# A change to a kernel

A Trainium2 kernel in raw Bass. Each change is traced through the code before it is run; then its result is given, and at the end why.

## The inputs

From the reference program:

~~~python
kernel_name = 'mk_adaln_ffn_d1_seqx_r4_ede8f9'
_drawn_inputs = setup_inputs
def setup_inputs(seed: int=0):
    np.random.seed(seed)
    _w = jnp.asarray
    def _rec_inputs():
        import jax
        import jax.numpy as jnp
        _rk = jax.random.key(seed)
        x = -0.000125 + 0.9999 * jax.random.normal(jax.random.fold_in(_rk, 1), (32, 256, 256), jnp.float32)
        _lenS = 256 - jax.random.randint(jax.random.fold_in(_rk, 7), (32,), 0, max(1, 256 // 4) + 1, jnp.int32)
        _lenS2 = 256 - jax.random.randint(jax.random.fold_in(_rk, 8), (32,), 0, max(1, 256 // 4) + 1, jnp.int32)
        cond_1024 = 0.00513981 + 1.0024 * jax.random.normal(jax.random.fold_in(_rk, 11), (32, 256), jnp.float32)
        return (x, cond_1024)
    x, cond_1024 = _rec_inputs()
    def _L0_cond_setup():
        import jax, jax.numpy as jnp
        import numpy as np
        IN_FEATURES = 256
        OUT_FEATURES = 256
        BATCH = 32
        SEQ = 256
        EPS = 1e-08
        key = jax.random.key(seed)
        k1, k2, k3 = jax.random.split(key, 3)
        Efou = jax.random.normal(k1, (BATCH, SEQ, IN_FEATURES), dtype=jnp.float32)
        y = jax.random.normal(k2, (BATCH, IN_FEATURES), dtype=jnp.float32)
        weight = jax.random.normal(k3, (IN_FEATURES, OUT_FEATURES), dtype=jnp.float32)
        return {'Efou': Efou, 'y': y, 'weight': weight}
    _L0_cond_all = _L0_cond_setup()
    _L0_cond_in = {k: v for k, v in _L0_cond_all.items() if k in ('weight',)}
    del _L0_cond_all
    def _L0_ffn_setup():
        import jax, jax.numpy as jnp
        import numpy as np
        B, S, D = (4, 512, 256)
        EXP = 4
        H = EXP * D
        E = 8
        TOP_K = 2
        key = jax.random.key(seed)
        ks = jax.random.split(key, 8)
        scale1 = 1.0 / np.sqrt(D)
        scale2 = 1.0 / np.sqrt(H)
        x = jax.random.normal(ks[0], (B, S, D), dtype=jnp.float32)
        W1 = jax.random.uniform(ks[1], (E, D, H), jnp.float32, -scale1, scale1)
        b1 = jax.random.uniform(ks[2], (E, H), jnp.float32, -scale1, scale1)
        W2 = jax.random.uniform(ks[3], (E, H, D), jnp.float32, -scale2, scale2)
        b2 = jax.random.uniform(ks[4], (E, D), jnp.float32, -scale2, scale2)
        Wr = jax.random.uniform(ks[5], (D, E), jnp.float32, -scale1, scale1)
        br = jax.random.uniform(ks[6], (E,), jnp.float32, -scale1, scale1)
        return {'input_emb': x, 'W1': W1, 'b1': b1, 'W2': W2, 'b2': b2, 'Wr': Wr, 'br': br}
    _L0_ffn_all = _L0_ffn_setup()
    _L0_ffn_in = {k: v for k, v in _L0_ffn_all.items() if k in ('W1', 'b1', 'W2', 'b2', 'Wr', 'br')}
    del _L0_ffn_all
    return {'x': x, 'cond_1024': cond_1024, 'L0_cond_weight': _L0_cond_in['weight'], 'L0_ffn_W1': _L0_ffn_in['W1'], 'L0_ffn_b1': _L0_ffn_in['b1'], 'L0_ffn_W2': _L0_ffn_in['W2'], 'L0_ffn_b2': _L0_ffn_in['b2'], 'L0_ffn_Wr': _L0_ffn_in['Wr'], 'L0_ffn_br': _L0_ffn_in['br']}
def setup_inputs(seed=0):
    import zlib
    import numpy as np
    out = dict(_drawn_inputs(seed))
    spreads = {}
    factors = {'L0_ffn_b1': 5.447, 'L0_ffn_b2': 4.419}
    for name, (base, spread) in spreads.items():
        noise = np.random.default_rng([zlib.crc32(name.encode()), seed]).standard_normal(out[name].shape)
        drawn = base * np.exp(spread * noise) if base else spread * noise
        out[name] = jnp.asarray(drawn.astype(out[name].dtype))
    for name, factor in factors.items():
        out[name] = (out[name] * factor).astype(out[name].dtype)
    return out
~~~

## The kernel

This version passes the check below. Parts that the changes do not touch are left out, as marked.

~~~python
import concourse.bass as bass
from concourse import mybir
from contextlib import ExitStack
def bass_adaln_moe_ffn(
    nc: bass.Bass,
    x: bass.AP,
    xT: bass.AP,
    condT: bass.AP,
    w: bass.AP,
    wT: bass.AP,
    wr: bass.AP,
    br: bass.AP,
# ... lines 13 to 17 left out
):
# ... lines 19 to 24 left out
    AX = mybir.AxisListType
    ds = bass.ds
    P = 128
    T, D = x.shape
    DC = D // P
    B = condT.shape[2]
    S = T // B
    ST = S // P
    NT = T // P
    E = br.shape[0]
    HC = b1.shape[2]
    NQ = experts.shape[1]
    CQ = HC // NQ
    QW = experts.shape[3]
    W1Q = DC * CQ * P
    TOPK = 2
    Q = (out.shape[0] - T) // P
    TB = Q * P
    UNITS = TOPK * T // P
    QB = 2
    TBT = QB * P
    NA = -(-(UNITS - 2 * E) // Q)
    LEFT = UNITS + E - 1 - Q * NA
    MAXB = NA + (LEFT + E) // QB
    NSC = Q * NA + QB * (MAXB - NA)
    MOVED = (Q - QB) * NA
    N_SPARE = -(-(NSC + Q) // Q)
    NHALF = -(-LEFT // QB)
    NJ = -(-T // TB)
# ... lines 54 to 57 left out
    NHP = 3
    NHX = 4
    HP = 2
    U = 8
    XG = 2
    NS = 4
    NX = 4
    NZ = 3
# ... lines 66 to 68 left out
    GT = U * ST
    NG = NT // GT
    HT = NT // 2
# ... lines 72 to 76 left out
    NTG = NT // TG
    HG = NTG // 2
    BG = 512 // P
    NSEG = 3 * E
    NJ1 = T // 2 // TB
    N1 = -(-(TOPK * T // 2 - E * (TB - 1)) // TB)
    NSC1 = N1 * Q
    NB_MIN = NA + -(-(UNITS - Q * NA) // QB)
    ACT_HI = (3, 6, 7)
    TAIL_HI = (0, 3, 6, 7)
    HPT = 3
    LATE_ACT = (8, 9, 12)
# ... lines 89 to 99 stand in the diff
    ctx = ExitStack()
    with ctx:
        def sb(name, shape, dt, stack=ctx):
            return stack.enter_context(nc.sbuf_tensor(name, shape, dt))
        def sem(name):
            return ctx.enter_context(nc.semaphore(name))
# ... lines 106 to 118 left out
        ident_r = sb("ident_r", [P, P], f32r)
# ... lines 120 to 146 left out
        logit = sb("logit", [P, HT, E], f32)
        expo = sb("expo", [P, HT, E], f32)
# ... lines 149 to 155 left out
        prefer = sb("prefer", [P, E], f32)
        chosen = sb("chosen", [P, E, NT], bf16)
        before = sb("before", [P, P], bf16)
        ones_bf = sb("ones_bf", [P, P], bf16)
        ident_bf = sb("ident_bf", [P, P], bf16)
        ones = sb("ones", [P, NSEG], f32)
        carry = sb("carry", [P, E, HT], f32)
        incl = [sb(f"incl{r}", [P, E, HT], f32) for r in range(2)]
# ... lines 164 to 171 left out
        more = sb("more", [P, E, NJ], f32)
        count_e = sb("count_e", [P, E], f32)
        nb_e = sb("nb_e", [P, E], f32)
        full_e = sb("full_e", [P, E], f32)
        full_q = sb("full_q", [P, E], f32)
        ends = sb("ends", [P, NSEG], f32)
        full_from = sb("full_from", [P, E], f32)
# ... lines 179 to 189 left out
        steps = sb("steps", [P, NJ], f32)
        blocks = sb("blocks", [P, MAXB + 1], f32)
        ended = sb("ended", [P, MAXB + 1], f32)
        row_no = sb("row_no", [P, 1], f32)
# ... lines 194 to 236 left out
        hot = sb("hot", [P, TOPK, HT, 2, E, 2], bf16, stage_b)
# ... lines 238 to 248 left out
        psum = ctx.enter_context(nc.psum_tensor("psum", [P, 8, 512], f32))
        bank = [psum[:, i, :] for i in range(8)]
        d_ps, dr_ps = bank[0], bank[1]
        m_ps = [bank[2 + c] for c in range(DC)]
        m_late_ps = [bank[3][:, 0:HB * E], bank[2][:, 0:HB * E]]
        z_ps = [psum[:, (4 + ST * u) % 8:(4 + ST * u) % 8 + ST, 0:ZW] for u in range(NZ)]
        def z_at(b):
            return z_ps[b % NZ if b < HB else (b + 1) % 2]
        side = bank[2]
        rank_ps = side[:, 0:E * HT].rearrange("p (e n) -> p e n", e=E)
# ... lines 259 to 269 stand in the diff
            into = [bank[0], bank[1], side, side][g // BG]
            return into[:, (g % BG) * P:(g % BG + 1) * P]
        def parts_before(g):
            if g == HG - 1:
                return HG
            return min((g // BG + 1) * BG, HG - 1) if g < HG else (g // BG + 1) * BG
        h_ps = [bank[i] for i in range(HPT)]
        y_ps = [bank[NHP + q] for q in range(Q)]
        zt_ps = [bank[NHP + Q + c] for c in range(DC)]
# ... lines 279 to 301 left out
        s_zps = sem("s_zps")
# ... lines 303 to 306 left out
        s_pickc = sem("s_pickc")
        s_pick = sem("s_pick")
        s_exp = sem("s_exp")
# ... lines 310 to 316 left out
        s_block = sem("s_block")
# ... lines 318 to 321 left out
        s_hot = sem("s_hot")
        s_hot2 = sem("s_hot2")
# ... lines 324 to 329 left out
        s_part = sem("s_part")
        s_psb = sem("s_psb")
        s_tab = sem("s_tab")
        s_dec = sem("s_dec")
# ... lines 334 to 337 left out
        s_raw = [sem(f"s_raw{k}") for k in range(NQ)]
        s_whi = sem("s_whi")
        s_wlo = sem("s_wlo")
        s_idxg = sem("s_idxg")
        s_idxp = sem("s_idxp")
        s_get = sem("s_get")
        s_hhi_act = sem("s_hhi_act")
        s_put = sem("s_put")
        s_zt = sem("s_zt")
        s_zhi = sem("s_zhi")
        s_zlo = sem("s_zlo")
        s_rnext = sem("s_rnext")
# ... lines 350 to 371 left out
        def last_of(eng):
            eng.wait_ge(s_blocks, N_BLOCKS)
            return eng.value_load(n_blocks[0:1, 1:2], min_val=NB_MIN - 1 - NA, max_val=MAXB - 1 - NA) + NA
        def row_hot_at(g):
            if g < HG:
                return early_row_hot[g][:]
            return row_hot[(LATE_DVE + LATE_ACT).index(g)][:]
        def is_early(b):
            return isinstance(b, int) and b < N1
        def row_of(b):
            return z_row[b % 2] if is_early(b) else z_row[0]
        def y_at(b):
            return y[b % 2] if isinstance(b, int) and b < N1 - 1 else y[0]
        def rows_here(eng, b, tail=False):
            if tail:
                eng.wait_ge(s_get, b * (16 * QB) + 16 * (QB + MOVED + Q - QB))
            else:
                eng.wait_ge(s_get, (b + 1) * (16 * Q))
        def act_hi(b, c, tail=False):
            if tail:
                return c in TAIL_HI
            return isinstance(b, int) and b < N1 - 1 and c in ACT_HI
        def hhi_act(b, c, tail):
            if tail:
                return b * len(TAIL_HI) + (N1 - 1) * len(ACT_HI) - NA * len(TAIL_HI) + TAIL_HI.index(c) + 1
            return b * len(ACT_HI) + ACT_HI.index(c) + 1
        def expert_of(eng, b):
            if is_early(b):
                eng.wait_ge(s_early, N_EARLY)
                return eng.value_load(early_expert[0:1, b:b + 1], min_val=0, max_val=E - 1)
            if isinstance(b, int):
                eng.wait_ge(s_blocks, N_BLOCKS)
            return eng.value_load(block_expert[0:1, ds(b, 1)], min_val=0, max_val=E - 1)
        def segment_of(eng, b):
            if is_early(b):
                return eng.value_load(early_expert[0:1, b:b + 1], min_val=0, max_val=E - 1)
            return eng.value_load(block_segment[0:1, ds(b, 1)], min_val=0, max_val=NSEG - 1)
        block = ctx.enter_context(nc.Block())
        @block.sync
        def _(sp):
# ... lines 412 to 428 left out
            sp.dma_start(br_rep[:], br.rearrange("(a e) -> a e", a=1).to_broadcast([P, E])).then_inc(s_bias, 16)
# ... lines 430 to 433 left out
            def load_d(i):
# ... lines 435 to 438 left out
                sp.dma_start(d_rep[:, u // U, u % U:u % U + end - first].rearrange("p b z -> p (b z)"),
                             d_rows[first:end, :].rearrange("(a b) z -> a (b z)", a=1)
                             .to_broadcast([P, (end - first) * ZW])).then_inc(s_drep[i], 16)
# ... lines 442 to 460 left out
            sp.dma_start(b2_all[:].rearrange("p e d -> p (e d)"),
                         b2.rearrange("(a e) d -> a (e d)", a=1).to_broadcast([P, E * D])).then_inc(s_expert_bias, 16)
            sp.wait_ge(s_wf, HB * N_FOLD)
            load_weights(0, 1)
            sp.wait_ge(s_xs, B * DC)
# ... lines 466 to 483 left out
        def _(pool):
# ... lines 485 to 488 left out
            pool.memset(ones[:], 1.0).then_inc(s_const, 1)
# ... lines 490 to 501 left out
            pool.iota(prefer[:], pattern=[[-1, E]], base=E, channel_multiplier=0, **exact).then_inc(s_const, 1)
            pool.iota(steps[:], pattern=[[TB, NJ]], base=0, channel_multiplier=0, **exact).then_inc(s_const, 1)
# ... lines 504 to 506 left out
            pool.iota(row_no[:], pattern=[[0, 1]], base=1, channel_multiplier=1, **exact).then_inc(s_const, 1)
# ... lines 508 to 510 left out
            pool.tensor_copy(ident_r[:], ident[:]).then_inc(s_const, 1)
# ... lines 512 to 514 left out
            def x_lo_of(b):
                pool.wait_ge(s_xhi, b + 1)
                pool.tensor_tensor(out=x_lo[b % NX][:], in0=x_s[b % NS][:], in1=x_hi[b % NX][:].bitcast(f32),
                                   op=ALU.subtract).then_inc(s_xlo, 1)
            def router_columns(b):
                if b >= 2:
                    pool.wait_ge(s_zps, b - 1)
                pool.tensor_copy(w_m[b % 2][:, :, :, D:ZW], m_all[:, :, :, b * E:(b + 1) * E]).then_inc(s_wm, 1)
            def folded_weights(b):
                if b >= HB + NW:
                    pool.wait_ge(s_zps, b - NW + 1)
                if b in D_PIECES:
                    pool.wait_ge(s_drep[D_PIECES.index(b)], 16)
# ... lines 528 to 530 left out
                pool.tensor_copy(w_f[b % NW][:, :, D:ZW], m_f32[:, :, b - HB, :]).then_inc(s_wf, 1)
# ... lines 532 to 541 left out
            for b in range(HB, B):
                folded_weights(b)
            def fetch(b, index, rows):
                for q in range(Q):
                    pool.indirect_dma_start(
                        out=row_of(b)[:, q, :], out_offset=None, in_=rows,
                        in_offset=bass.IndirectOffsetOnAxis(ap=index[:, b * Q + q:b * Q + q + 1], axis=0)
                    ).then_inc(s_get, 16)
            def rows_written():
                for g in range(2, NG):
                    pool.wait_ge(s_zst[g], 16)
            def gather(b, tail=False):
                tiles = QB if tail else Q
                pool.tensor_copy(idx_get[:, 0:tiles], idx_all[:, ds(tiles_of(b, tail), tiles)]).then_inc(s_idxg, 1)
                pool.wait_ge(s_spare, Q * 16)
                pool.wait_ge(s_idxg, b - 1)
                for q in range(tiles):
                    pool.indirect_dma_start(
                        out=z_row[0][:, q, :], out_offset=None, in_=z_rows,
                        in_offset=bass.IndirectOffsetOnAxis(ap=idx_get[:, q:q + 1], axis=0)).then_inc(s_get, 16)
            def row_free(b):
                pool.wait_ge(s_zt, b + 1)
                pool.wait_ge(s_rnext, b + 1)
            def y_ready(b, tail=False):
                pool.wait_ge(s_y, tiles_of(b + 1, tail))
                if tail:
                    pool.wait_ge(s_put, b * (16 * QB) + 16 * (Q + MOVED))
# ... lines 569 to 586 left out
            pool.wait_ge(s_idxg, N1 - 1)
            pool.wait_ge(s_idxp, N1 - 1)
            pool.wait_ge(s_zst[0], 16)
            pool.wait_ge(s_zst[1], 16)
            pool.wait_ge(s_idx_early, 1)
            fetch(0, idx_early, z_rows[0:T // 2, :])
            pool.wait_ge(s_get, 16 * Q)
            fetch(1, idx_early, z_rows[0:T // 2, :])
            for b in range(N1):
                row_free(b)
                if b + 2 < N1:
                    pool.wait_ge(s_get, (b + 2) * 16 * Q)
                    fetch(b + 2, idx_early, z_rows[0:T // 2, :])
                if b + 1 == N1:
                    pool.wait_ge(s_idx, 2)
                    rows_written()
                    pool.wait_ge(s_spare, Q * 16)
                    fetch(b + 1, idx_all, z_rows)
# ... lines 605 to 626 left out
            pool.wait_ge(s_put, last * (16 * QB) + 16 * (Q + MOVED))
            pool.tensor_copy(idx_last[:, 0:QB], idx_all[:, ds(tiles_of(last, True), QB)]).then_inc(s_idx_last, 1)
# ... lines 629 to 635 left out
        def _(act):
            act.wait_ge(s_const, 8)
            act.activation(tables[:], zero[:, 0:1], ACT.Sqrt).then_inc(s_tables, 1)
            def x_s_of(b):
                j = b // XG
                if b % XG == 0:
                    act.wait_ge(s_x[j % NXS], (j // NXS + 1) * 16)
                for c in range(DC):
                    act.activation(x_s[b % NS][:, c, :], x_slot(j)[:, c, (b % XG) * S:(b % XG + 1) * S],
                                   ACT.Copy, scale=ys[:, c, b:b + 1]).then_inc(s_xs, 1)
            def x_hi_of(b):
                act.wait_ge(s_xs, (b + 1) * DC)
                act.activation(x_hi[b % NX][:], x_s[b % NS][:], ACT.Copy).then_inc(s_xhi, 1)
            act.wait_ge(s_ys, 1)
            def z_copy(b):
                act.wait_ge(s_zps, b + 1)
                g, u = b // U, b % U
                if b == (NG - 1) * U:
                    act.wait_ge(s_zst[0], 16)
# ... lines 655 to 661 stand in the diff
            for b in range(HB):
                if b >= NS:
                    act.wait_ge(s_xlo, b - NS + 1)
                if b >= 1:
                    x_s_of(b)
                if b > NX:
                    act.wait_ge(s_zps, b - NX)
# ... lines 669 to 672 left out
            act.wait_ge(s_zps, HB - NX)
# ... lines 674 to 682 left out
            def row_hot_of(n):
                act.wait_ge(s_part, HG)
                act.wait_ge(s_away, (n + 1) * TG * TOPK)
                act.activation(row_hot_at(LATE_ACT[n]), away[:], ACT.Relu, bias=ones[:, 0:1],
                               scale=-1.0).then_inc(s_rowhot2, 1)
            def hot_scaled(r, k):
                act.wait_ge(s_hot, 2 * (r + 1))
                act.activation(hot[:, k, :, 1], hot[:, k, :, 0], ACT.Copy, scale=row_no[:, 0:1]).then_inc(s_hot2, 1)
            def partial_of(g):
                act.wait_ge(s_part, parts_before(g))
                act.activation(partial[:, g * P:(g + 1) * P], part_at(g),
                               ACT.Copy, scale=weight_j[:, g:g + 1]).then_inc(s_psb, 1)
            def col_of_of(r, o, a):
                act.wait_ge(s_column, 2 * r + o + 1)
                tiles = slice(0, NT if r else HT)
                act.activation(col_of[:, tiles, a, :, o], by_tile(column[o][:, :, tiles]), ACT.Copy,
                               bias=float(o)).then_inc(s_colof, 1)
            def weights_hi(b, k, seg, fresh):
                act.wait_ge(s_raw[k], seg * 16 + 16)
                if not fresh:
                    act.wait_ge(s_h2, (b - 1) * HC + (k + 1) * CQ)
                act.activation(w_hi[k][:], raw[k][:], ACT.Copy).then_inc(s_whi, 1)
            def z_hi_of(b, fresh, width=TB):
                act.wait_ge(s_zt, b + 1)
                if not fresh:
                    act.wait_ge(s_h1, b * HC)
                for c in range(DC):
                    act.activation(z_hi[:, c, 0:width], zt_ps[c][:, 0:width], ACT.Copy).then_inc(s_zhi, 1)
# ... lines 711 to 713 left out
            def second_half(b, c):
# ... lines 715 to 718 left out
                if (b, c) == (0, 7):
                    act.wait_ge(s_latepick, 3)
                    act.activation(expo[:], logit[:], ACT.Exp).then_inc(s_exp, 1)
# ... lines 722 to 756 left out
            def block_of_act(b, fresh, tail=False, final=False):
                wide = tail or is_early(b)
                width, n_h = (TBT, HPT) if tail else (TB, HP)
# ... lines 760 to 791 left out
                    return
                z_hi_of(b + 1, False, width)
                if wide:
                    weights_hi(b + 1, 1, seg_next, False)
# ... lines 796 to 828 stand in the diff
                block_of_act(b, False)
            last = last_of(act)
            with act.Fori(NA, last) as b:
                block_of_act(b, False, True)
            block_of_act(last, False, True, True)
        @block.vector
        def _(dve):
# ... lines 836 to 845 left out
            def w_m_lo(u):
                for c in range(DC):
                    dve.tensor_tensor(out=w_m[u][:, 1, c, 0:D], in0=w_sb[:, c, :],
                                      in1=w_m[u][:, 0, c, 0:D].bitcast(f32), op=ALU.subtract).then_inc(s_w, 1)
# ... lines 850 to 863 left out
            def router_factors(n):
                some = slice(n * HB, (n + 1) * HB)
                dve.tensor_tensor(out=dwr[:, n], in0=dT[:, :, some].unsqueeze(3).to_broadcast([P, DC, HB, E]),
                                  in1=wr_sb[:].unsqueeze(2).to_broadcast([P, DC, HB, E]), op=ALU.mult).then_inc(s_d, 1)
# ... lines 868 to 871 left out
            for c in range(DC):
                dve.tensor_copy(d_sb[:, c * P:(c + 1) * P], dr_ps[0:B, c * P:(c + 1) * P]).then_inc(s_drow, 1)
            dve.wait_ge(s_m, 1)
            for c in range(DC):
                dve.tensor_copy(m_all[:, 0, c, :], m_ps[c][:, 0:HB * E]).then_inc(s_w, 1)
            dve.wait_ge(s_w, 5 * DC)
            for c in range(DC):
                dve.tensor_tensor(out=m_all[:, 1, c, :], in0=m_ps[c][:, 0:HB * E],
                                  in1=m_all[:, 0, c, :].bitcast(f32), op=ALU.subtract).then_inc(s_w, 1)
            dve.wait_ge(s_w, 6 * DC)
            router_factors(1)
            def late_columns():
                dve.wait_ge(s_m, 2)
# ... lines 885 to 891 stand in the diff
                dve.wait_ge(s_zps, b + 1)
                g, u = b // U, b % U
                if b in D_PIECES:
                    dve.wait_ge(s_drep[D_PIECES.index(b)], 16)
                dve.tensor_tensor(out=z_of_group[g][:, u * ST:(u + 1) * ST, :], in0=z_at(b),
                                  in1=d_rep[:, g % 2, u:u + 1, :].to_broadcast([P, ST, ZW]), op=ALU.mult).then_inc(s_z, 1)
# ... lines 898 to 910 stand in the diff
                prefer_all = prefer[:].unsqueeze(1).to_broadcast([P, width, E])
                def over_e(a):
                    return a[:, 0:width].unsqueeze(2).to_broadcast([P, width, E])
                if n == 1:
                    dve.wait_ge(s_z, min(g + 1, 2) * U)
                    if g == 2:
                        dve.wait_ge(s_zcopy, B - HB)
# ... lines 918 to 921 left out
                    ins = dve.tensor_tensor(out=rest, in0=scores, in1=bias, op=ALU.add)
                else:
                    dve.wait_ge(counted, base + n - 1)
                if n == 2:
                    ins = dve.tensor_reduce(top[:, 0:width], rest, AX.X, ALU.max)
                if n == 3:
# ... lines 928 to 934 stand in the diff
                if n == 6:
                    ins = dve.tensor_tensor(out=first_g, in0=tie, in1=over_e(best), op=ALU.is_equal)
                if n == 7:
                    ins = dve.scalar_tensor_tensor(out=rest, in0=first_g, scalar=FAR, in1=logit_g,
# ... lines 939 to 949 left out
                if n == 13:
                    dve.tensor_tensor(out=chosen_g, in0=tie, in1=first_g, op=ALU.add).then_inc(s_chosen, 1)
                    ins = dve.tensor_copy(second_g, tie)
                if n == 14:
                    dve.wait_ge(s_exp, g + 1)
# ... lines 955 to 966 left out
            def signal(ins, s):
                done[s.name] = done.get(s.name, 0) + 1
                ins.then_inc(s, 1)
            def by_expert(a, n):
                return a.unsqueeze(2).to_broadcast([P, E, n])
            def position(n, r):
# ... lines 973 to 997 left out
                if n == 8:
                    dve.tensor_scalar(over[:, 0], place[:], float(P), None, ALU.is_ge).then_inc(s_place, 1)
                    signal(dve.tensor_scalar(over[:, 1], place[:], float(P), None, ALU.is_lt), s_place)
                    done[s_place.name] += 1
                if n == 9:
                    dve.scalar_tensor_tensor(out=neg_row[:], in0=over[:, 0], scalar=float(P), in1=place[:],
                                             op0=ALU.mult, op1=ALU.subtract).then_inc(s_negrow, 1)
                    signal(dve.scalar_tensor_tensor(out=row[:] if r else row_ps, in0=over[:, 0], scalar=-float(P),
                                                    in1=place[:], op0=ALU.mult, op1=ALU.add), s_place)
                if n in (10, 11):
                    if r:
                        dve.wait_ge(s_part, HG)
                    o = 11 - n
                    dve.tensor_tensor(out=hot[:, :, :, 0, :, o], in0=picks[:, :, half, :],
                                      in1=over[:, 1 - o].unsqueeze(3).to_broadcast([P, TOPK, HT, E]),
                                      op=ALU.mult).then_inc(s_hot, 1)
# ... lines 1014 to 1016 left out
            def row_hot_of(r, g):
                if r:
                    dve.wait_ge(s_part, HG)
                t = (g - r * HG) * TG
                dve.tensor_tensor(out=row_hot_at(g).rearrange("p t k r -> p k t r"),
                                  in0=iota_row[:].unsqueeze(1).unsqueeze(1).to_broadcast([P, TOPK, TG, P]),
                                  in1=(row[:] if r else row_ps)[:, :, t:t + TG].unsqueeze(3).to_broadcast([P, TOPK, TG, P]),
# ... lines 1024 to 1041 stand in the diff
                                         in1=ends[:, 0:E].unsqueeze(1).to_broadcast([P, N1, E]), op=ALU.is_ge), s_block)
                dve.tensor_copy(blocks_to[:, 0:E], ends[:, 0:E]).then_inc(s_early, 1)
                last(s_block)
                signal(dve.tensor_reduce(ended[:, 0:N1], past[:], AX.X, ALU.add), s_block)
# ... lines 1046 to 1056 left out
            def beyond(r, o):
                tiles = slice(0, NT if r else HT)
                n = NT if r else HT
                if r:
                    dve.wait_ge(s_colof, 4)
                dve.wait_ge(s_dec, 1)
                signal(dve.scalar_tensor_tensor(out=column[o][:, :, tiles], in0=col_i[:, :, tiles], scalar=float(o),
                                                in1=by_expert(full_q[:], n), op0=ALU.add, op1=ALU.is_ge), s_block)
# ... lines 1065 to 1077 left out
            def tail_jump(o):
                last(s_block)
                signal(dve.tensor_tensor(out=in_tail, in0=in_tail, in1=by_expert(jump_tail[:], NT), op=ALU.mult), s_block)
            def late_column(o):
                last(s_block)
                dve.tensor_tensor(out=column[o][:], in0=column[o][:], in1=in_tail, op=ALU.add).then_inc(s_column, 1)
            for b in range(HB):
                z_of(b)
# ... lines 1086 to 1092 stand in the diff
            for n in range(1, N_PICK + 1):
                pick_step(n, 1)
# ... lines 1095 to 1114 stand in the diff
                              1.0, None, ALU.add).then_inc(s_colof, 2)
            row_hot_of(0, 7)
            dve.wait_ge(s_colps, 1)
            step(dve.tensor_copy(col_j[:, 0:HG], col_ps[:, 0:HG]), s_colj)
            dve.tensor_tensor(out=col_hot_early[:], in0=iota_col[:, 0:NSC1].unsqueeze(1).to_broadcast([P, HG, NSC1]),
                              in1=col_j[:, 0:HG].unsqueeze(2).to_broadcast([P, HG, NSC1]),
# ... lines 1121 to 1124 left out
            def second_half(n):
# ... lines 1126 to 1162 left out
                if n == 36:
                    last(s_block)
                    dve.tensor_tensor(out=late_e[:], in0=nb_e[:], in1=full_e[:], op=ALU.subtract).then_inc(s_block, 1)
# ... lines 1166 to 1176 left out
                if n == 37:
                    last(s_block)
                    dve.tensor_tensor_scan(given_to[:], ones[:, 0:E], give[:], 0.0, ALU.mult, ALU.add).then_inc(s_block, 1)
# ... lines 1180 to 1197 left out
                if n == 39:
# ... lines 1199 to 1204 left out
                    dve.tensor_scalar(whole_q[:], late_e[:], float(Q), None, ALU.mult).then_inc(s_block, 1)
                    dve.tensor_tensor(out=jump[:], in0=ends[:, E - 1:2 * E - 1], in1=ends[:, 0:E],
                                      op=ALU.subtract).then_inc(s_block, 1)
# ... lines 1208 to 1211 left out
                    dve.tensor_scalar(jump[:], jump[:], float(Q), None, ALU.mult).then_inc(s_block, 1)
# ... lines 1213 to 1248 left out
                if n == 52:
                    signal(dve.tensor_tensor(out=past_late[:], in0=blocks[:].unsqueeze(2).to_broadcast([P, MAXB + 1, NSEG]),
                                             in1=ends[:].unsqueeze(1).to_broadcast([P, MAXB + 1, NSEG]), op=ALU.is_ge), s_block)
                    dve.tensor_copy(blocks_to[:, E:NSEG], ends[:, E:NSEG]).then_inc(s_blocks, 1)
                    dve.tensor_copy(n_blocks[:, 0:1], ends[:, NSEG - 1:NSEG]).then_inc(s_blocks, 1)
# ... lines 1254 to 1285 left out
            def z_lo_of(b, width=TB):
                for c in range(DC):
                    dve.wait_ge(s_zhi, b * DC + c + 1)
                    dve.tensor_tensor(out=z_lo[:, c, 0:width], in0=zt_ps[c][:, 0:width], in1=z_hi[:, c, 0:width].bitcast(f32),
                                      op=ALU.subtract).then_inc(s_zlo, 1)
            def take_weights(b, fresh, tail=False):
# ... lines 1292 to 1296 left out
                dve.tensor_copy(r_next[:, 0:tiles],
                                row_of(b)[:, 0:tiles, ds(e + D, 1)].rearrange("p q a -> p (q a)")).then_inc(s_rnext, 1)
            def y_of(b, counted=s_y, tail=False):
                tiles = QB if tail else Q
                dve.wait_ge(s_b2r, tiles_of(b + 1, tail))
                if tail:
                    dve.wait_ge(s_put, b * (16 * QB) + 16 * (Q + MOVED))
                else:
                    dve.wait_ge(s_put, (b if isinstance(b, int) and b < N1 - 1 else b + 1) * (16 * Q))
                for q in range(tiles):
                    if q < tiles - 1:
                        dve.wait_ge(s_rows_done, b * (tiles - 1) + q + 1 + (NA * (Q - QB) if tail else 0))
# ... lines 1309 to 1317 left out
            def block_of_dve(b, fresh, tail=False, final=False):
                width = TBT if tail else TB
# ... lines 1320 to 1328 left out
                for c in range(HC):
# ... lines 1330 to 1336 left out
                    else:
                        dve.tensor_copy(h_hi[i][:, 0:width], h[c % NHP][:, 0:width]).then_inc(s_hhi, 1 + given)
                        given = 0
                        dve.wait_ge(s_hhi, b * HC + c + 1)
                    dve.tensor_tensor(out=h_lo[i][:, 0:width], in0=h[c % NHP][:, 0:width], in1=h_hi[i][:, 0:width].bitcast(f32),
                                      op=ALU.subtract).then_inc(s_hlo, 1)
# ... lines 1343 to 1374 left out
            dve.wait_ge(s_put, last_block * (16 * QB) + 16 * (Q + MOVED + QB))
            dve.tensor_copy(r_cur[:], r_next[:]).then_inc(s_rcur, 1)
        @block.tensor
        def _(pe):
# ... lines 1379 to 1398 left out
            def project_plain(b, tiles=range(ST)):
                if 0 in tiles:
                    pe.wait_ge(s_xs, (b + 1) * DC)
                    pe.wait_ge(s_wf, (b - HB + 1) * N_FOLD)
                    if b < HB + 2:
                        pe.wait_ge(s_z, (b - HB) * 2 + HB - 2)
                    else:
                        pe.wait_ge(s_zcopy, b - HB - 1)
                for j in tiles:
                    for c in range(DC):
                        ins = pe.matmul(z_at(b)[:, j, :], x_s[b % NS][:, c, j * P:(j + 1) * P], w_f[b % NW][:, c, :],
                                        start=(c == 0), stop=(c == DC - 1))
                if ST - 1 in tiles:
                    ins.then_inc(s_zps, 1)
            def project(b):
# ... lines 1414 to 1417 left out
                if b >= NZ:
                    pe.wait_ge(s_z, b - NZ + 1)
# ... lines 1420 to 1425 left out
                        ins = pe.matmul(zp, x_lo[b % NX][:, c, t], w_m[b % 2][:, 0, c, :], start=False,
                                        stop=(c == DC - 1))
                ins.then_inc(s_zps, 1)
# ... lines 1429 to 1434 stand in the diff
            for b in range(HB):
                project(b)
                if b == NZ - 1:
                    pe.wait_ge(s_d, 7)
                    router_products(1, m_late_ps)
            def parts(r, g):
                if g in LATE_ACT:
                    pe.wait_ge(s_rowhot2, LATE_ACT.index(g) + 1)
                else:
                    pe.wait_ge(s_rowhot, (tuple(range(HG)) + LATE_DVE).index(g) + 1)
                rows = row_hot_at(g)
                if g >= HG + BG:
                    pe.wait_ge(s_psb, HG + BG)
                for t in range(TG):
                    for k in range(TOPK):
                        ins = pe.matmul(part_at(g)[t * JW:(t + 1) * JW, :],
                                        hot[:, k, (g - r * HG) * TG + t].rearrange("p s e o -> p (s e o)"),
                                        rows[:, t, k, :], start=(k == 0), stop=(k == TOPK - 1))
                ins.then_inc(s_part, 1)
            def columns(r):
                pe.wait_ge(s_colof, 4 * (r + 1))
                for g in range(NTG if r else HG):
                    ins = pe.matmul(col_ps[:, g:g + 1],
                                    col_of[:, g * TG:(g + 1) * TG].rearrange("p t s e o -> p (t s e o)"),
                                    ident_bf[:, 0:1], start=True, stop=True)
                ins.then_inc(s_colps, 1)
            def table(r):
                groups, width = (NTG, NSC) if r else (HG, NSC1)
                pe.wait_ge(s_colhot, 1 + 4 * r)
                for g in range(groups):
                    pe.wait_ge(s_psb, g + 1)
# ... lines 1466 to 1479 stand in the diff
                if b == AT_PARTS:
# ... lines 1481 to 1489 stand in the diff
                if (b, c) == (7, 6):
                    pe.wait_ge(s_hot2, 2 * TOPK)
                    for g in range(HG, HG + BG):
                        parts(1, g)
                if (b, c) == (8, 6):
                    for g in range(HG + BG, NTG):
                        parts(1, g)
                if (b, c) == (10, 6):
                    pe.wait_ge(s_psb, NTG)
                    columns(1)
                if (b, c) == (11, 7):
                    table(1)
            def transpose_z(b, tail=False):
                rows_here(pe, b, tail)
                for c in range(DC):
                    for q in range(QB if tail else Q):
                        ins = pe.transpose(zt_ps[c][:, q * P:(q + 1) * P].bitcast(f32r),
                                           row_of(b)[:, q, c * P:(c + 1) * P].bitcast(f32r), ident_r[:])
                ins.then_inc(s_zt, 1)
            def w1(part, c, dc):
                o = dc * CQ * P + (c % CQ) * P
                return part[c // CQ][:, o:o + P]
            def w2(part, c):
                o = W1Q + (c % CQ) * D
                return part[c // CQ][:, o:o + D]
            def first_product(b, c, fresh, tail):
                width, n_h = (TBT, HPT) if tail else (TB, HP)
                if c % CQ == 0:
                    pe.wait_ge(s_wlo, (b + 1) * NQ + c // CQ + 1)
# ... lines 1519 to 1535 left out
            def second_product(b, c, fresh, tail):
                tiles = QB if tail else Q
                pe.wait_ge(s_hlo, b * HC + c + 1)
                if c == 0 and fresh:
                    pe.wait_ge(s_zcopy, B - HB)
# ... lines 1541 to 1556 left out
            def block_of_pe(b, fresh, tail=False, final=False):
# ... lines 1558 to 1564 left out
                    if is_early(b):
                        second_half(b, c)
                if final:
                    last_products(b, lag)
                    return
                for c in range(HC - lag, HC):
# ... lines 1571 to 1576 stand in the diff
                block_of_pe(b, False)
            last = last_of(pe)
            with pe.Fori(NA, last) as b:
                block_of_pe(b, False, True)
            block_of_pe(last, False, True, True)
def kernel(**inputs):
# ... lines 1583 to 1586 left out
    P = 128
    Q = 3
    a = {k: _np.asarray(v) for k, v in inputs.items()}
    x = a["x"]
    B, S, D = x.shape
    w = a["L0_cond_weight"]
    W1, W2 = a["L0_ffn_W1"], a["L0_ffn_W2"]
    E, _, H = W1.shape
    HC, DC, NQ = H // P, D // P, 4
# ... lines 1596 to 1622 left out
~~~

## The check

Each version is built for the chip and then run in the instruction-level simulator with its race detector on. The run must end, and the outputs must be finite and agree with the reference within bounds. A version can fail by a data race, a semaphore race, a deadlock, NaN or inf, wrong values, a read of memory that it has not written, or a refusal by the build. The simulator fills memory that was never written with NaN and refuses most reads of bytes that still belong to an earlier tile.

## Change 1, to the kernel above

~~~diff
--- before.py
+++ after.py
@@ -89,11 +89,10 @@
     LATE_DVE = tuple(g for g in range(HG, NTG) if g not in LATE_ACT)
     HB = B // 2
     AT_RANK = HB + 3
-    AT_PARTS = HB + 11
+    AT_SCALED = (HB + 7, HB + 8)
+    AT_PARTS = HB + 10
+    AT_MORE_PARTS = HB + 12
     AT_COLUMN = HB + 12
-    AT_TABLE = HB + 13
-    AT_LAST_PART = HB + 13
-    AT_WEIGHTS = HB + 13
     INIT = 8
     z_rows = nc.dram_tensor("z_rows", (T + TB, ZW), f32, kind="Internal").ap()
     d_rows = nc.dram_tensor("d_rows", (B, ZW), f32, kind="Internal").ap()
@@ -259,11 +258,14 @@
         total_ps = side[:, E * HT:2 * E * HT].rearrange("p (e n) -> p e n", e=E)
         col_ps, table_ps = side[:, 0:NTG], side[:, NTG:NTG + NSC]
         pick_ps = bank[3].rearrange("p (k n e) -> p k n e", k=4, e=E)
-        prefer_ps, bias_ps, tie_ps, rest_ps = [pick_ps[:, k] for k in range(4)]
+        bias_ps, tie_ps, rest_ps = [pick_ps[:, k] for k in range(3)]
         rank_sum_ps = bank[3][:, 0:HT * E].rearrange("p (n e) -> p n e", e=E)
         over_ps = bank[3][:, HT * E:HT * E + 2 * TOPK * HT].rearrange("p (a k n) -> p a k n", a=2, k=TOPK)
         row_ps = bank[3][:, HT * E + 2 * TOPK * HT:HT * E + 3 * TOPK * HT].rearrange("p (k n) -> p k n", k=TOPK)
         ahead_ps = total_ps.bitcast(i32)
+        logit_ps = side[:, 0:GT * E].rearrange("p (n e) -> p n e", e=E)
+        n_rows = HT * E + 3 * TOPK * HT
+        count_ps, full_ps = bank[3][:, n_rows:n_rows + E], bank[3][:, n_rows + E:n_rows + 2 * E]
         def part_at(g):
             if g == HG - 1:
                 return bank[3][:, 0:P]
@@ -655,7 +657,7 @@
                 act.activation(z_of_group[g][:, u * ST:(u + 1) * ST, :], z_at(b), ACT.Copy).then_inc(s_zcopy, 1)
             def exps(g):
                 act.wait_ge(s_pick, g * N_PICK + 3)
-                act.activation(expo[:, 0:GT], logit[:, 0:GT], ACT.Exp).then_inc(s_exp, 1)
+                act.activation(expo[:, 0:GT], logit_ps, ACT.Exp).then_inc(s_exp, 1)
             x_s_of(0)
             act.wait_ge(s_v, 1)
             act.activation(root[:], v[:], ACT.Sqrt).then_inc(s_root, 1)
@@ -796,33 +798,33 @@
             for b in range(HB, HB + NS - 1):
                 act.wait_ge(s_zps, b - NS + 1)
                 x_s_of(b)
-            for b in range(HB, B):
-                if b == AT_LAST_PART:
-                    for g in range(BG, HG - 1):
-                        partial_of(g)
+            for b in range(HB, B - NZ):
                 z_copy(b)
-                if b == AT_LAST_PART:
-                    partial_of(HG - 1)
-                if b == AT_WEIGHTS:
-                    act.wait_ge(s_part, HG)
-                    expert_of(act, 0)
-                    seg_first = segment_of(act, 0)
-                    weights_hi(0, 0, seg_first, True)
-                    weights_hi(0, 1, seg_first, True)
+                if b in AT_SCALED:
+                    hot_scaled(0, AT_SCALED.index(b))
                 if b == AT_PARTS:
                     for g in range(BG):
                         partial_of(g)
-                if b + NS - 1 < B:
-                    act.wait_ge(s_zps, b)
-                    x_s_of(b + NS - 1)
+                act.wait_ge(s_zps, b)
+                x_s_of(b + NS - 1)
+                if b == HB:
+                    exps(1)
                 if b == AT_COLUMN:
                     for a in range(2):
                         col_of_of(0, 0, a)
-                if b == HB:
-                    exps(1)
+            for g in range(BG, HG):
+                partial_of(g)
+            act.wait_ge(s_part, HG)
+            expert_of(act, 0)
+            seg_first = segment_of(act, 0)
+            weights_hi(0, 0, seg_first, True)
+            weights_hi(0, 1, seg_first, True)
+            z_copy(B - 3)
+            z_copy(B - 2)
             act.wait_ge(s_bias, N_BIAS * 16)
             act.wait_ge(s_expert_bias, 2 * 16)
             z_hi_of(0, True)
+            z_copy(B - 1)
             for b in range(N1):
                 block_of_act(b, b == 0)
             with act.Fori(N1, NA) as b:
@@ -885,7 +887,6 @@
                 for c in range(DC):
                     dve.tensor_copy(m_f32[:, c].rearrange("p b e -> p (b e)"), m_late_ps[c]).then_inc(s_mf32, 1)
                 dve.wait_ge(s_mf32, DC)
-                dve.tensor_copy(prefer_ps, prefer[:].unsqueeze(1).to_broadcast([P, GT, E])).then_inc(s_pickc, 1)
                 dve.wait_ge(s_bias, 2 * 16)
                 dve.tensor_copy(bias_ps, br_rep[:].unsqueeze(1).to_broadcast([P, GT, E])).then_inc(s_pickc, 1)
             def z_of(b):
@@ -898,13 +899,13 @@
             def pick_step(n, g):
                 if g < 2:
                     width, tiles, zs = GT, slice(g * GT, (g + 1) * GT), z_of_group[g]
-                    tie, rest, prefer_g = tie_ps, rest_ps, prefer_ps
+                    tie, rest = tie_ps, rest_ps
                     counted, base = s_pick, g * N_PICK
                 else:
                     width, tiles, zs = HT, slice(HT, NT), z_all[:]
                     tie, rest = tie_late[:], rest_late[:]
                     counted, base = s_latepick, 0
-                logit_g, expo_g = logit[:, 0:width], expo[:, 0:width]
+                logit_g, expo_g = logit_ps if g < 2 else logit[:], expo[:, 0:width]
                 scores = zs[:, :, D:ZW]
                 first_g, second_g = picks[:, 0, tiles, :], picks[:, 1, tiles, :]
                 chosen_g = chosen[:, :, tiles].rearrange("p e n -> p n e")
@@ -928,7 +929,7 @@
                     ins = dve.tensor_tensor(out=logit_g, in0=rest, in1=over_e(top), op=ALU.subtract)
                 if n == 4:
                     ins = dve.scalar_tensor_tensor(out=tie, in0=logit_g, scalar=0.0,
-                                                   in1=prefer_ps if g < 2 else prefer_all,
+                                                   in1=prefer_all,
                                                    op0=ALU.is_ge, op1=ALU.mult)
                 if n == 5:
                     ins = dve.tensor_reduce(best[:, 0:width], tie, AX.X, ALU.max)
@@ -1024,18 +1025,20 @@
                                   op=ALU.is_equal).then_inc(s_rowhot, 1)
             def full_blocks(n):
                 if n == 1:
-                    c1 = incl[0][:, :, HT - 1]
-                    signal(dve.tensor_tensor(out=more[:, :, 0:NJ1], in0=by_expert(c1, NJ1),
-                                             in1=steps[:, 1:NJ1 + 1].unsqueeze(1).to_broadcast([P, E, NJ1]), op=ALU.is_ge), s_block)
+                    signal(dve.tensor_copy(count_ps, incl[0][:, :, HT - 1]), s_block)
                     return
                 last(s_block)
                 if n == 2:
-                    signal(dve.tensor_reduce(full_e[:], more[:, :, 0:NJ1], AX.X, ALU.add), s_block)
+                    signal(dve.tensor_tensor(out=more[:, :, 0:NJ1], in0=by_expert(count_ps, NJ1),
+                                             in1=steps[:, 1:NJ1 + 1].unsqueeze(1).to_broadcast([P, E, NJ1]), op=ALU.is_ge), s_block)
                 if n == 3:
-                    signal(dve.tensor_tensor_scan(ends[:, 0:E], ones[:, 0:E], full_e[:], 0.0, ALU.mult, ALU.add), s_block)
-                    dve.tensor_scalar(full_q[:], full_e[:], float(Q), None, ALU.mult).then_inc(s_dec, 1)
+                    signal(dve.tensor_reduce(full_ps, more[:, :, 0:NJ1], AX.X, ALU.add), s_block)
                 if n == 4:
-                    signal(dve.tensor_tensor(out=full_from[:], in0=ends[:, 0:E], in1=full_e[:], op=ALU.subtract), s_block)
+                    signal(dve.tensor_tensor_scan(ends[:, 0:E], ones[:, 0:E], full_ps, 0.0, ALU.mult, ALU.add), s_block)
+                    dve.tensor_scalar(full_q[:], full_ps, float(Q), None, ALU.mult).then_inc(s_dec, 1)
+                if n == 5:
+                    signal(dve.tensor_tensor(out=full_from[:], in0=ends[:, 0:E], in1=full_ps, op=ALU.subtract), s_block)
+                    signal(dve.tensor_copy(full_e[:], full_ps), s_block)
             def early_tables():
                 last(s_block)
                 signal(dve.tensor_tensor(out=past[:], in0=blocks[:, 0:N1].unsqueeze(2).to_broadcast([P, N1, E]),
@@ -1086,7 +1089,7 @@
                 if b == NZ - 1:
                     late_columns()
                 if b == U:
-                    dve.wait_ge(s_pickc, 2)
+                    dve.wait_ge(s_pickc, 1)
                 if b >= U:
                     for n in PICK[b % U]:
                         pick_step(n, 0)
@@ -1095,20 +1098,16 @@
             dve.wait_ge(s_pick, 2 * N_PICK)
             for n in (1, 2, 4, 5, 6, 7, 8, 9, 10, 11, 12):
                 position(n, 0)
-            dve.wait_ge(s_hot, 2)
-            for k in range(TOPK):
-                dve.tensor_scalar(hot[:, k, :, 1], hot[:, k, :, 0], row_no[:, 0:1], None, ALU.mult).then_inc(s_hot2, 1)
             last(s_place)
-            for n in range(1, 5):
+            for n in range(1, 6):
                 row_hot_of(0, n - 1)
                 full_blocks(n)
-            row_hot_of(0, 4)
+            row_hot_of(0, 5)
+            row_hot_of(0, 6)
             first_column(0)
             beyond(0, 0)
-            row_hot_of(0, 5)
+            beyond(0, 1)
             early_column(0)
-            beyond(0, 1)
-            row_hot_of(0, 6)
             early_column(1)
             dve.wait_ge(s_column, 2)
             dve.tensor_scalar(col_of[:, 0:HT, :, :, 1], by_tile(column[1][:, :, 0:HT]).unsqueeze(2).to_broadcast([P, HT, 2, E]),
@@ -1429,6 +1428,8 @@
             def ranks(r):
                 half = chosen[:, :, r * HT:(r + 1) * HT]
                 pe.wait_ge(s_chosen, r + 2)
+                if r == 0:
+                    pe.wait_ge(s_exp, 2)
                 pe.matmul(rank_ps, before[:], half, start=True, stop=True).then_inc(s_rank, 1)
                 pe.matmul(total_ps, ones_bf[:], half, start=True, stop=True).then_inc(s_rank, 1)
             pe.wait_ge(s_w, 6 * DC)
@@ -1466,14 +1467,7 @@
                     ins = pe.matmul(table_ps[:, 0:width], partial[:, g * P:(g + 1) * P], (col_hot if r else col_hot_early)[:, g, :],
                                     start=(g == 0), stop=(g == groups - 1))
                 ins.then_inc(s_tab, 1)
-            for b in range(HB, B):
-                if b == AT_TABLE + 1:
-                    project_plain(b, range(1))
-                    columns(0)
-                    parts(0, HG - 1)
-                    table(0)
-                    project_plain(b, range(1, ST))
-                    continue
+            for b in range(HB, B - NZ):
                 project_plain(b)
                 if b == AT_RANK:
                     ranks(0)
@@ -1481,9 +1475,20 @@
                     pe.wait_ge(s_hot2, TOPK)
                     for g in range(BG):
                         parts(0, g)
-                if b == AT_TABLE:
+                if b == AT_MORE_PARTS:
                     for g in range(BG, HG - 1):
                         parts(0, g)
+            project_plain(B - 3, range(1))
+            columns(0)
+            parts(0, HG - 1)
+            table(0)
+            project_plain(B - 3, range(1, ST))
+            pe.wait_ge(s_whi, CQ)
+            project_plain(B - 2, range(1))
+            pe.wait_ge(s_get, 16)
+            project_plain(B - 2, range(1, ST))
+            pe.wait_ge(s_get, 2 * 16)
+            project_plain(B - 1, range(1))
             def second_half(b, c):
                 if (b, c) == (3, 1):
                     ranks(1)
@@ -1571,6 +1576,7 @@
                     second_product(b, c, fresh, tail)
             pe.wait_ge(s_zcopy, B - HB - 1)
             transpose_z(0)
+            project_plain(B - 1, range(1, ST))
             for b in range(N1):
                 block_of_pe(b, b == 0)
             with pe.Fori(N1, NA) as b:
~~~

### Trace

1. The hunks in order.
- Constants: `AT_SCALED = (HB + 7, HB + 8)`, `AT_PARTS` 27→26, new `AT_MORE_PARTS` 28. Three names are removed.
- PSUM names: `prefer_ps` goes. `bias_ps, tie_ps, rest_ps` take slots 0 to 2 of bank 3. New are `logit_ps` in bank 2 and `count_ps`, `full_ps` in bank 3.
- `exps` reads `logit_ps`.
- ACT late loop: 13 trips, with `hot_scaled` and an unrolled end.
- `late_columns`: one copy fewer on `s_pickc`.
- `pick_step`: `logit_g` in PSUM, `prefer_all` in SBUF.
- `full_blocks`: five steps through `count_ps` and `full_ps`.
- DVE: wait on `s_pickc` is 1. The scaling of `hot` leaves DVE, and row hots and columns are reordered.
- PE: `ranks(0)` waits on `s_exp` 2. Projections 29 to 31 are unrolled with waits on `s_whi` and `s_get`. The second tile of 31 moves after `transpose_z(0)`.

2. Sizes. T=8192, B=32, HB=16, E=8, Q=3, HC=8, CQ=2, HT=32, GT=16 and N1=14. The calls and `LATE_ACT` fit HG=8, TG=4. A bank is 512 fp32 columns.

3. PSUM ranges. `logit_ps` is bank 2 columns 0:128, and `m_late_ps[1]` is the same range. `late_columns` copies it out and waits `s_mf32` DC before any pick step, so that use ends first. `bias_ps` sits on `m_late_ps[0]`, and the same wait closes it. `row_ps` is bank 3 384:448, `count_ps` 448:456, `full_ps` 456:464. These are disjoint and within 512.

4. Operands. Step 3 reads `rest` in PSUM and `top` in SBUF. Step 4 reads `logit_ps` with `prefer_all`. Step 7 reads `first_g` in SBUF with `logit_ps`. The scan reads `ones` and `full_ps`. The Trainium skill's PSUM page allows one PSUM tensor input on VectorE, and each printed form has one, with fp32 writes. Left-out lines of `pick_step` cannot be checked for `prefer_g`.

5. Is `logit_ps` overwritten early? Group 1's step 3 follows group 0's step 14, which waits `s_exp` 1. `ranks(0)` writes bank 2 after `s_chosen` 2 and `pe.wait_ge(s_exp, 2)`. Both readers are covered. A smaller doubt: `exps` and DVE step 4 are both released by `s_pick` base+3 and both read bank 2. On silicon two engines reading one bank and quadrant collide. As a plain data race, read against read changes no bytes. This stays a possible fault.

6. `full_blocks`. n=1 writes `count_ps`, n=2 waits `last(s_block)` and writes `more`, n=3 reduces to `full_ps`, n=4 scans and writes `full_q` with `s_dec`, n=5 writes `full_from` and `full_e`. Each reader follows a `last(s_block)`. PE's `parts(0, 7)` writes bank 3 0:128 only after `s_rowhot` 8, which comes from `row_hot_of(0, 7)`, behind all these reads. Row hots run 0 to 4, then 5, 6, 7: eight increments.

7. `hot`. The removed DVE wait was `s_hot` 2. ACT now waits it in `hot_scaled(0, k)` at b=23 and b=24, giving `s_hot2` 2, which PE awaits at b=26. ACT's trip 24 needs from PE only `s_zps` 25, which PE reaches before that. There is no cycle. `row_no` is a [P,1] scale, the form the second half already issues.

8. Late columns. `beyond(0, 1)` writes `column[1]`, `early_column(0)` still gives the first `s_column`. The bodies of `early_column` are left out. `s_colof` gets two from ACT and two from DVE, so `columns(0)` at 4 passes.

9. z banks. `z_at(28)` is banks 6,7; 29 is 4,5; 30 is 6,7; 31 is 4,5. Projection 29 waits `s_zcopy` 12, 30 waits 13, 31 waits 14. ACT makes 13 copies in the loop (16 to 28), then `z_copy(29)` and `z_copy(30)`, giving 15. `transpose_z(0)` writes banks 6,7 after `s_zcopy` 15, so z(30) has been read. The second tile of 31 is in bank 5, and `y_ps` waits `s_zcopy` 16. ACT's `z_hi_of(0, True)` waits `s_zt` 1, issued before that tile, so `z_copy(31)` follows without a cycle.

10. `pe.wait_ge(s_whi, CQ)` needs `weights_hi(0,0)` and `(0,1)`. ACT reaches them after `partial_of(7)`, fed by `parts(0, 7)` already issued. SP's `load_weights(0, 1)` waits for all `s_wf`, and `folded_weights(31)` waits `s_zps` 32−NW. PE has 30 completed by then, enough for NW of 2 or more. `s_xs` 64 comes from `x_s_of(31)` at ACT's b=28. SP's remaining waits are left out; no deadlock follows from printed lines.

11. `pe.wait_ge(s_get, 16)` and `pe.wait_ge(s_get, 2 * 16)`. Who increments? `fetch(0, ...)` issues q=0,1,2 with `.then_inc(s_get, 16)` each and no wait between them. So three DMAs on one semaphore are in flight, final value 48. Which one meets 16? The Trainium skill's DMA page says each DMA issued from Pool posts sixteen separate increments from engines that finish independently, and that two in flight on one semaphore can fill each other's count. The value 16 can be any mix of the three DMAs, and so can 32.

12. Does anything order them? The gathers write different `q` slices, and nothing between them waits. The existing code avoids this shape. Outside its tail form `rows_here` waits full multiples of 48, and Pool itself waits `s_get` 16*Q before `fetch(1, ...)` and `(b + 2) * 16 * Q` before the next, though no data there needs it. PE reads no gathered row on the partial waits, since `rows_here` still waits 48. So values stay right, but the waits themselves are ambiguous.

13. Weighing. Step 11's fault is present on every schedule, because three unordered increments stand against the waits at 16 and 32. Step 5's shared reads and the left-out lines of step 10 are only possible faults. The forecast is a semaphore race reported at PE's new waits on `s_get`. The main uncertainty is whether the detector treats same-queue gathers as ordered.

Verdict before the run: it fails with a semaphore race (chance of passing: 35 in 100).

### Result

The version failed with a data race.

~~~text
PsumBankConflict: PSUM bank conflict (core 0): Activation READ(psum) and the earlier DVE READ(psum) both use PSUM bank 2, partitions 0-31, and nothing orders them: the earlier instruction is DVE instruction #42 and engine Activation is only synchronized with DVE instructions through #41.
Prior Instruction I-4420 : DVE TensorScalarPtr wait:S[s_pick]>=3 out=[dt.float32@psum_set+1664:[[4096, 128], [1, 128]]] in=[dt.float32@psum_set+1024:[[4096, 128], [1, 128]], 0, dt.float32@prefer_set:[[8, 128], [0, 16], [1, 8]]] op0=AluOpType.is_ge reverse0=False op1=AluOpType.mult reverse1=False apply_transpose=False is_tensor_scalar_addr=False is_scalar_tensor_tensor=True is_tensor_tensor_scan=False negate_second_output=False  update:S[s_pick]++1
Current Instruction I-1600 : ACT Activation wait:S[s_pick]>=3 out=[dt.float32@expo_set:[[256, 128], [1, 128]]] in=[dt.float32@psum_set+1024:[[4096, 128], [1, 128]], 0, 1, 0] func=ActivationFunctionType.Exp  update:S[s_exp]++1
~~~

## Trying a fix

Step 5 found it. The Activation READ is `exps` reading `logit_ps`; the earlier DVE READ, instruction #42, is pick step 4. Both wait `s_pick`>=3, so bank 2 has no order. Making step 4 wait for `s_exp` also orders step 7's read and covers group 1.

~~~diff
--- before.py
+++ after.py
@@ -929,4 +929,6 @@
                     ins = dve.tensor_tensor(out=logit_g, in0=rest, in1=over_e(top), op=ALU.subtract)
                 if n == 4:
+                    if g < 2:
+                        dve.wait_ge(s_exp, g + 1)
                     ins = dve.scalar_tensor_tensor(out=tie, in0=logit_g, scalar=0.0,
                                                    in1=prefer_all,
~~~

The Exp now runs between steps 3 and 4 of each PSUM group, so DVE's next touch of bank 2 follows it. The placement of `exps(0)` and the contents of `PICK` are left out; with nine `z_of` calls done, PE reaches `s_zps` 12, so ACT likely gets there without a cycle. The larger risk is a second fault this one hid: the waits on `s_get` 16 and 32 while three gathers are in flight. Chance of passing: 57 in 100.

The patched version failed with a semaphore race.

~~~text
SemaphoreRace: PE (I-6866) waits for semaphore $180 s_get >= 16, which can be met by Pool (I-984) (incremented it to 16) and also by Pool (I-990) (incremented it to 48): on hardware the wait may pass after either.
~~~

### A second try, on top of the first

The first fault is gone: the bank 2 message no longer appears, and a race it hid now shows, as step 11 forecast. `fetch(0, ...)` issues Q=3 gathers with no wait between them, each adding 16 to `s_get`, so 48 in all. I-984 is credited with 16 and I-990 with 48, so I-990 is likely the third gather. Nothing orders these increments against each other or after PE's wait, so `pe.wait_ge(s_get, 16)`, added by the change, may pass on any of them. The wait at `2 * 16` has the same slip. A repair needs a count that only all three gathers meet. Waiting for `Q * 16` at the first place keeps the hold on PE, and the second wait then has nothing left to add and goes.

~~~diff
--- before.py
+++ after.py
@@ -1488,7 +1488,6 @@
             pe.wait_ge(s_whi, CQ)
             project_plain(B - 2, range(1))
-            pe.wait_ge(s_get, 16)
+            pe.wait_ge(s_get, Q * 16)
             project_plain(B - 2, range(1, ST))
-            pe.wait_ge(s_get, 2 * 16)
             project_plain(B - 1, range(1))
             def second_half(b, c):
~~~

All three gathers of block 0 must land to reach 48, and `fetch(1, ...)` is issued only after Pool itself has waited for 48, so its increments are ordered after the counted ones. `rows_here` makes the same wait later. No new cycle is seen, because no wait separates the three gathers. What remains is a later fault in code this run may not have reached, such as the moved second tile of projection 31. Chance of passing: 77 in 100.

The patched version passed the check.

The run confirms both orders: the Exp before step 4, and one full count of `s_get` before PE goes on. It does not test either `s_get` edit alone, and the patched version was not run on a chip. The patch cures both faults. It gives up step 4's overlap with the Exp and PE's release gather by gather. "A repair needs a count that only all three gathers meet" is too strict: one semaphore per gather, as `s_raw` has per part, would also do. Placing `exps(0)` was a guess at left-out lines.

## Why change 1 failed

The deciding rule is that two engines in one PSUM bank and one 32-partition quadrant need an order, reads included. The check's message reports this, and the Trainium skill's PSUM page agrees. In the kernel before the change the same two waits stood, and `logit` in SBUF protected them.

A chip would be harmed whenever the reads overlap, which a shared release makes likely (not run). The same page measures ScalarE-read against VectorE-read as raising `PSUM_COLLISION`, with status 1004 and mostly wrong data.

The second fault has its own rule: among DMA increments like these, one that a wait does not count is safe only when it is ordered after the wait, or after the increments that the wait counted.

The trace in hindsight. Step 5 found the exact pair, both "released by `s_pick` base+3", and then set it aside: "As a plain data race, read against read changes no bytes. This stays a possible fault." It assumed that the check's race class needs a write, although the run shows that the class also takes in a PSUM bank conflict between two reads. No printed wait orders the pair on any schedule. It also comes in group 0, before the gathers, so it is met first. Step 13 ranked it below the later fault for the same wrong reason.

Step 11 is a separate finding, and it holds: once the first fault was mended, the run stopped at the wait on 16 as a semaphore race. Step 12 also holds that PE reads no gathered row on the partial waits.

To carry over. When an operand moves from SBUF to PSUM, list every engine that reads or writes that bank. Two engines released by the same semaphore value, with nothing else to order them, can collide there even if both only read. When several DMAs in flight share one semaphore, wait for their full sum or give each its own.
